# A change to a kernel

A Trainium2 kernel in raw Bass. Each change is traced through the code before it is run; then its result is given, and at the end why.

## The inputs

From the reference program:

~~~python
kernel_name = 'mk_gnn_resnorm_d4_gnn_r8_7e25ef'
~~~

The reference program's inputs, by name, type and shape:

~~~text
x: float32 [6250, 64]
src: int32 [206250]
dst: int32 [206250]
edge_attr_32: float32 [206250, 32]
edge_weight: float32 [206250]
edge_weight_n2: float32 [206250]
L0_gnn_W_low: float32 [64, 64]
L0_gnn_W_high: float32 [64, 64]
L0_gnn_W_mlp: float32 [64, 64]
L0_gnn_av_low: float32 [64, 1]
L0_gnn_av_high: float32 [64, 1]
L0_gnn_av_mlp: float32 [64, 1]
L0_gnn_att_vec: float32 [3, 3]
L1_gnn_u: float32 [16, 1]
L1_gnn_W1: float32 [97, 128]
L1_gnn_b1: float32 [128]
L1_gnn_W2: float32 [128, 64]
L1_gnn_b2: float32 [64]
L2_gnn_g: float32 [64, 256]
L2_gnn_mu: float32 [4, 2]
L2_gnn_sigma: float32 [4, 2]
L2_gnn_root: float32 [64, 64]
L2_gnn_bias: float32 [64]
L3_gnn_W1: float32 [64, 160]
L3_gnn_b1: float32 [64]
L3_gnn_W2: float32 [64, 64]
L3_gnn_b2: float32 [64]
L3_gnn_w_ih: float32 [192, 64]
L3_gnn_w_hh: float32 [192, 64]
L3_gnn_b_ih: float32 [192]
L3_gnn_b_hh: float32 [192]
~~~

## The kernel

This version passes the check below. Parts that the changes do not touch are left out, as marked.

~~~python
import concourse.bass as bass
from concourse import mybir
from contextlib import ExitStack
P = 128
CB = 32
BE = P * CB
SC = 10
SR = P * SC
NR = 4
SUB = 7
D = 64
F = 32
RW = F + 4
AT_DST, AT_LOW, AT_HIGH, AT_SRC = F, F + 1, F + 2, F + 3
HID = 128
W = 128
# ... lines 17 to 35 left out
    z.n, z.e, z.NBK, z.EP = n, e, blocks, blocks * BE
    z.NT, z.NP, z.NB = tiles, tiles * P, tiles // TB
# ... lines 38 to 46 left out
def at(g, size=1):
    return bass.ds(g * size, size)
# ... lines 49 to 64 left out
    def sb(name, shape, dt=fp32):
        return ctx.enter_context(nc.sbuf_tensor(name, shape, dt))
    def ps(name, shape, dt=fp32):
        return ctx.enter_context(nc.psum_tensor(name, shape, dt))
    def sem(name):
        return nc.alloc_semaphore(name)
    return sb, ps, sem
def setup(nc, z, k, a):
    NBK = z.NBK
    with ExitStack() as ctx:
        sb, ps, sem = make(nc, ctx)
# ... lines 76 to 103 left out
        x_in = sem("x_in")
# ... lines 105 to 118 left out
            def _(act):
                act.dma_start(src_g[:, :], a["src_rows"].rearrange("(g e) -> g e", g=NBK)).then_inc(rows_loaded, 16)
                act.dma_start(dst_i[:, :], a["dst_pc"]).then_inc(dst_loaded, 16)
                act.wait_ge(lo_ready, 1)
                act.dma_start(a["lo_d"], lo_b[:, :]).then_inc(lo_out, 16)
                act.wait_ge(lo_out, 16)
# ... lines 125 to 196 left out
def placing(nc, z, k, a):
    NT, NBK, HC = z.NT, z.NBK, CB // 2
    BK = 8
    with ExitStack() as ctx:
        sb, ps, sem = make(nc, ctx)
        row = [sb(f"row{j}", [P, CB, RW]) for j in range(3)]
# ... lines 203 to 216 left out
        grid = [sb(f"grid{j}", [P, NT, RW]) for j in range(3)]
        dst_f = sb("dst_f", [P, NT])
        drel = [sb(f"drel{j}", [P, NT]) for j in range(3)]
# ... lines 220 to 233 left out
        row_in = [sem(f"row_in{j}") for j in range(3)]
        rows_out = [sem(f"rows_out{j}") for j in range(3)]
        lo_in = sem("lo_in")
        grid_in = [sem(f"grid_in{j}") for j in range(3)]
# ... lines 238 to 241 left out
            sem(n) for n in ("hot_ready", "lo_hot_ready", "cum_ready", "upto_ready", "found_ready", "found_read",
                             "sec_ready", "tot_ready", "place_ready", "val_ready", "hot16_ready", "sub_done", "grid_used",
                             "drel_ready", "deg_ready", "ones16_set", "placing_starts"))
        NS = NT // SUB
        gv = a["pay_d"][0:z.grid_rows, :].rearrange("(b l s) w -> b l (s w)", l=P, s=NT)
# ... lines 247 to 253 left out
        with nc.Block() as block:
            @block.sync
            def _(sp):
                def load_grid(b, i, j):
                    sp.wait_ge(rows_out[j], i * (CB * 16) + CB * 16)
                    sp.sem_inc(starts, 1)
                    sp.wait_ge(grid_used, b + 1)
                    sp.sem_inc(starts, 1)
                    sp.dma_start(grid[j][:, :, :].rearrange("p s w -> p (s w)"),
                                 gv[at(b)].rearrange("b l w -> (b l) w")).then_inc(grid_in[j], 16)
# ... lines 264 to 279 left out
            def _(pool):
                def stage(b, i, j):
                    pool.wait_ge(filled[j], i * 32 + 32)
                    pool.wait_ge(row_in[j], i * 16 + 16)
                    pool.wait_ge(place_ready, b + 1)
                    pool.sem_inc(k.pool_steps, 1)
                    for c in range(CB):
                        pool.indirect_dma_start(a["pay_d"][:, :], bass.IndirectOffsetOnAxis(ap=place[j][:, c:c + 1], axis=0),
                                                row[j][:, c, :], None).then_inc(rows_out[j], 16)
                over_thirds(pool, NBK, stage)
            @block.scalar
            def _(act):
                sc = nc.scalar
                def keep(b, i, j):
                    act.wait_ge(drel_ready, b + 1)
                    act.dma_start(a["drel_d"][at(b)].rearrange("b p s -> (b p) s"), drel[j][:, :]).then_inc(drel_out[j], 16)
                    act.wait_ge(deg_ready, b + 1)
                    act.dma_start(a["deg_w_d"][at(b), :], deg_w[j][:, :]).then_inc(deg_out[j], 16)
                def mark(b, i, j):
                    for u in range(NS):
                        act.wait_ge(val_ready, b * NS + (u + 1))
                        sc.activation(hot16[u % 2][:, :], onehot[u % 2][:, :, :].rearrange("p s w -> p (s w)"),
                                      ACT.Copy).then_inc(hot16_ready, 1)
# ... lines 303 to 318 left out
            def _(pe):
                mm = nc.tensor.matmul
# ... lines 321 to 373 left out
            def _(dve):
# ... lines 375 to 392 left out
                def ranks(b):
                    for h in range(2):
                        part = slice(h * HC, (h + 1) * HC)
# ... lines 396 to 491 left out
def over_rounds(eng, z, k, body):
    thirds = z.NBK // 3
    rounds = n_rounds(eng, k)
# ... lines 495 to 502 left out
def over_triples(eng, z, k, prepare, finish):
    thirds = z.NBK // 3
    rounds = n_rounds(eng, k)
# ... lines 506 to 514 left out
def n_rounds(eng, k):
    return eng.value_load(k.counts_i[0:1, 0:1], min_val=1, max_val=NR)
# ... lines 517 to 522 left out
def layer0_rest(nc, z, k, a):
    NBK = z.NBK
    with ExitStack() as ctx:
        sb, ps, sem = make(nc, ctx)
        row = [sb(f"r0_row{j}", [P, SC, RW]) for j in range(3)]
# ... lines 528 to 546 left out
        row_in = [sem(f"r0_row_in{j}") for j in range(3)]
        x_in = [sem(f"r0_x_in{j}") for j in range(3)]
# ... lines 549 to 551 left out
        with nc.Block() as block:
            @block.sync
            def _(sp):
                sp.dma_start(deg_w[:, :], a["deg_w_d"].rearrange("(a g) w -> a (g w)", a=1)).then_inc(deg_in, 16)
                def body(n, m, b, j, r):
                    sp.wait_ge(free, n + 1)
                    sp.sem_inc(k.sync_steps, 1)
                    sp.dma_start(row[j][:, :, :].rearrange("p c w -> p (c w)"),
                                 sv[bass.ds(b * NR + r, 1)].rearrange("k p w -> (k p) w")).then_inc(row_in[j], 16)
                    sp.dma_start(zv[at(b)], a["none"]).then_inc(cleared, 16)
                    sp.dma_start(dv[at(b)], a["far"]).then_inc(cleared, 16)
                over_rounds(sp, z, k, body)
                sp.dma_start(a["drel_d"][NR * NBK].rearrange("p s -> (p s)"), a["far"][0, 0:P * z.NT]).then_inc(cleared, 16)
                rounds = n_rounds(sp, k)
# ... lines 566 to 571 left out
            def _(pool):
                def body(n, m, b, j, r):
                    pool.wait_ge(row_in[j], m * 16 + 16)
                    pool.sem_inc(k.pool_steps, 1)
                    for c in range(SC):
                        pool.indirect_dma_start(xs[j][:, c, :], None, a["x"][:, :],
                                                bass.IndirectOffsetOnAxis(ap=row[j][:, c, AT_SRC:AT_SRC + 1].bitcast(i32), axis=0)
                                                ).then_inc(x_in[j], 16)
                over_rounds(pool, z, k, body)
            @block.scalar
            def _(act):
                count = n_windows(act, k)
                def body(n, m, b, j, r):
                    before = windows_before(act, z, k, m)
                    with act.Fori(0, count) as w:
                        act.wait_ge(onehot_ready[j], before + m + w + 1)
                        nc.scalar.activation(hot16[j][:, :], onehot[j][:, :, :].rearrange("p c w -> p (c w)"),
                                             ACT.Copy).then_inc(hot16_ready[j], 1)
                over_rounds(act, z, k, body)
            @block.tensor
            def _(pe):
                mm = nc.tensor.matmul
# ... lines 594 to 685 left out
def layer0_nodes(nc, z, k, a):
    with ExitStack() as ctx:
        sb, ps, sem = make(nc, ctx)
# ... lines 689 to 705 left out
        consts_in, x_in, staged, mm, relu, feats, sig, logit, expd, eps_in, eps_out, done = (
# ... lines 707 to 811 left out
        sb, ps, sem = make(nc, ctx)
# ... lines 813 to 822 left out
    NT = z.NT
    with ExitStack() as ctx:
        sb, ps, sem = make(nc, ctx)
# ... lines 826 to 836 left out
            def _(pe):
                nc.tensor.matmul(below[:, :], k.after[:, :], k.cnt_sec[:, :], start=True, stop=True).then_inc(sums, 1)
                nc.tensor.matmul(total[:, :], k.ones[:, :], k.cnt_sec[:, :], start=True, stop=True).then_inc(sums, 1)
            @block.gpsimd
            def _(pool):
                pool.iota(steps_i[:, :], pattern=[[4096, z.pairs]], base=3 * 2048, channel_multiplier=0).then_inc(iotas, 1)
                pool.iota(trash_i[:, :], pattern=[[P, 3 * SC]], base=z.SR4, channel_multiplier=1).then_inc(iotas, 1)
# ... lines 844 to 874 left out
def layer1_scatter(nc, z, k, a):
    NT = z.NT
    with ExitStack() as ctx:
        sb, ps, sem = make(nc, ctx)
        row = [sb(f"s_row{j}", [P, SC, RW]) for j in range(3)]
        place = [sb(f"s_place{j}", [P, SC], i32) for j in range(3)]
        nothing = sb("s_nothing", [P, 4 * RW])
# ... lines 882 to 889 left out
        ident_b = sb("s_ident_b", [P, P], bf16)
# ... lines 891 to 897 left out
        turned = ps("s_turned", [P, 2, 1024], bf16)
        cum = ps("s_cum", [P, 512])
        found = ps("s_found", [P, 512])
        row_in = [sem(f"s_row_in{j}") for j in range(3)]
# ... lines 902 to 908 left out
        with nc.Block() as block:
# ... lines 910 to 921 left out
                def body(n, m, b, j, r):
                    sp.wait_ge(rows_out[j], m * (SC * 16) + 16)
                    sp.sem_inc(k.sync_steps, 1)
                    sp.dma_start(row[j][:, :, :].rearrange("p c w -> p (c w)"),
                                 sv[bass.ds(b * NR + r, 1)].rearrange("k p w -> (k p) w")).then_inc(row_in[j], 16)
                over_rounds(sp, z, k, body)
            @block.gpsimd
            def _(pool):
# ... lines 930 to 936 left out
                def body(n, m, b, j, r):
                    pool.wait_ge(place_ready, n + 1)
                    pool.sem_inc(k.pool_steps, 1)
                    for c in range(SC):
                        pool.indirect_dma_start(a["sorted_d"][:, :], bass.IndirectOffsetOnAxis(ap=place[j][:, c:c + 1], axis=0),
                                                row[j][:, c, :], None).then_inc(rows_out[j], 16)
                over_rounds(pool, z, k, body)
                rounds = pool.value_load(k.counts_i[0:1, 0:1], min_val=1, max_val=NR)
# ... lines 945 to 948 left out
            def _(act):
                sc = nc.scalar
                def body(n, m, b, j, r):
                    act.wait_ge(keys_ready, n + 1)
                    sc.activation(keys[:, :, :], key[:, :].unsqueeze(2).to_broadcast([P, SC, P]), ACT.Copy).then_inc(bc_in, 1)
                    act.wait_ge(turned_ready, n + 1)
                    sc.activation(lo_hot[:, 0:8 * P], turned[:, 0, :], ACT.Copy).then_inc(lo_hot_ready, 1)
                    sc.activation(lo_hot[:, 8 * P:SC * P], turned[:, 1, 0:2 * P], ACT.Copy).then_inc(lo_hot_ready, 1)
                over_rounds(act, z, k, body)
            @block.tensor
            def _(pe):
                mm = nc.tensor.matmul
# ... lines 961 to 1033 left out
def layer1_scan(nc, z, k, a):
    TU = 4
    S = TU * P
    with ExitStack() as ctx:
        sb, ps, sem = make(nc, ctx)
# ... lines 1039 to 1052 left out
        laid, key_laid, turned, keys_ready, same_ready, cut_ready, scanned, back_ready, st_ready, starts = (
            sem(n) for n in ("laid_out", "key_laid_out", "turned", "keys_ready", "same_ready", "cut_ready", "scanned", "back_ready", "st_ready", "store_starts"))
        with nc.Block() as block:
            @block.sync
            def _(sp):
                pairs = scan_pairs(sp, z, k)
                def step(j, b):
                    wait(sp, laid, j - 1)
                    wait(sp, key_laid, j - 1)
                    sp.sem_inc(starts, 1)
                    for q in range(4):
                        sp.dma_start(ld[b][:, q, :], quarter(a["sorted_d"], z, pairs, q, j)).then_inc(ld_in[b], 16)
                over_pairs(sp, pairs, step)
# ... lines 1066 to 1146 left out
            def _(dve):
                v = nc.vector
                def step(j, b):
# ... lines 1150 to 1153 left out
                    first = isinstance(j, int) and j == 0
# ... lines 1155 to 1161 left out
def layer1_nodes(nc, z, k, a):
    Z = 3 * F + 2
    with ExitStack() as ctx:
        sb, ps, sem = make(nc, ctx)
# ... lines 1166 to 1190 left out
        with nc.Block() as block:
            @block.sync
            def _(sp):
                sp.dma_start(w1[0:Z - 1, :], a["L1_gnn_W1"]).then_inc(consts_in, 16)
                sp.dma_start(w1[Z - 1:Z, :], a["L1_gnn_b1"].rearrange("(a h) -> a h", a=1)).then_inc(consts_in, 16)
                sp.dma_start(w2[:, :], a["L1_gnn_W2"]).then_inc(consts_in, 16)
                sp.dma_start(b2[:, :], a["L1_gnn_b2"].rearrange("(a h) -> a h", a=1).to_broadcast([P, D])).then_inc(consts_in, 16)
                sp.dma_start(u[:, :], a["L1_gnn_u"][0:1, :].to_broadcast([P, 1])).then_inc(consts_in, 16)
                pairs = scan_pairs(sp, z, k)
                for q in range(3):
                    sp.dma_start(edge[:, q, :], quarter(a["scan_d"], z, pairs, q + 1, -1)[P - 1:P, 3 * 2 * F:4 * 2 * F]
                                 .to_broadcast([P, 2 * F])).then_inc(edge_in, 16)
            @block.gpsimd
            def _(pool):
                for t in range(z.NT):
                    pool.indirect_dma_start(ends[:, t, :], None, a["scan_d"][:, :],
                                            bass.IndirectOffsetOnAxis(ap=k.end_i[:, t:t + 1], axis=0)).then_inc(ends_in, 16)
            @block.vector
            def _(dve):
# ... lines 1210 to 1228 left out
                def features(b):
# ... lines 1230 to 1233 left out
                    for q in range(4):
                        part = ends[:, at(b, TB), :] if q == 3 else edge[:, q, :].unsqueeze(1).to_broadcast([P, TB, 2 * F])
# ... lines 1236 to 1294 left out
        sb, ps, sem = make(nc, ctx)
# ... lines 1296 to 1304 left out
def layer2_tables(nc, z, k, a):
    with ExitStack() as ctx:
        sb, ps, sem = make(nc, ctx)
# ... lines 1308 to 1319 left out
        with nc.Block() as block:
            @block.sync
            def _(sp):
                sp.dma_start(mu[:, :, :], a["L2_gnn_mu"].unsqueeze(0).to_broadcast([P, 4, 2])).then_inc(consts_in, 16)
                sp.dma_start(sigma[:, :, :], a["L2_gnn_sigma"].unsqueeze(0).to_broadcast([P, 4, 2])).then_inc(consts_in, 16)
                sp.wait_ge(xg_ready, 2)
                sp.dma_start(a["xg_d"].rearrange("(t p) w -> p t w", p=P), xg[:, :, :]).then_inc(xg_out, 16)
                sp.wait_ge(xg_out, 16)
            @block.gpsimd
            def _(pool):
                pool.tensor_copy(xg[:, :, 0:D], k.x[:, :].rearrange("p (t d) -> p t d", d=D)).then_inc(xg_ready, 1)
            @block.scalar
            def _(act):
# ... lines 1333 to 1336 left out
                def keep(b, s):
                    source = left[b % 2] if s else scaled[b % 2][:, :, :, :].rearrange("p t k d -> p (t k d)")
                    nc.scalar.activation(k.y[s][:, b * TB:(b + 1) * TB, :].rearrange("p t w -> p (t w)"), source[:, :],
                                         ACT.Copy).then_inc(part_ready, 1)
# ... lines 1341 to 1348 left out
            def _(dve):
# ... lines 1350 to 1382 left out
                def rest(b, s, source):
                    part = k.y[s][:, b * TB:(b + 1) * TB, :].rearrange("p t w -> p (t w)")
                    dve.wait_ge(part_ready, 3 * b + s + 1)
                    v.tensor_tensor(left[b % 2][:, :], source, part, ALU.subtract).then_inc(left_ready, 1)
# ... lines 1387 to 1394 left out
def layer2_edges(nc, z, k, a):
    NBK, NT = z.NBK, z.NT
    NS = NT // SUB
    with ExitStack() as ctx:
        sb, ps, sem = make(nc, ctx)
        row = [sb(f"g_row{j}", [P, SC, RW]) for j in range(3)]
        xs = [sb(f"g_x{j}", [P, SC, D + 4]) for j in range(3)]
        drel = [sb(f"g_drel{j}", [P, NT]) for j in range(3)]
        val = sb("g_val", [P, SC, 4, D])
        hot = [sb(f"g_hot{u}", [P, SUB, W], bf16) for u in range(NS)]
# ... lines 1405 to 1409 left out
        win_s = ps("g_win_s", [P, 2, 512])
        row_in = [sem(f"g_row_in{j}") for j in range(3)]
        drel_in = [sem(f"g_drel_in{j}") for j in range(3)]
# ... lines 1413 to 1418 stand in the diff
            def _(sp):
                def load_drel(n, j):
                    sp.dma_start(drel[j][:, :], a["drel_d"][at(n)].rearrange("n p s -> (n p) s")).then_inc(drel_in[j], 16)
                def body(n, m, b, j, r):
                    sp.wait_ge(free, n + 1)
                    sp.sem_inc(k.sync_steps, 1)
                    load_drel(n, j)
                    sp.dma_start(row[j][:, :, :].rearrange("p c w -> p (c w)"),
                                 sv[bass.ds(b * NR + r, 1)].rearrange("k p w -> (k p) w")).then_inc(row_in[j], 16)
                over_rounds(sp, z, k, body)
                rounds = n_rounds(sp, k)
                sp.wait_ge(free, rounds * NBK + 1)
                sp.sem_inc(k.sync_steps, 1)
                load_drel(rounds * NBK, 0)
            @block.gpsimd
            def _(pool):
                def body(n, m, b, j, r):
                    pool.wait_ge(row_in[j], m * 16 + 16)
                    pool.sem_inc(k.pool_steps, 1)
                    for c in range(SC):
# ... lines 1439 to 1441 left out
                        pool.indirect_dma_start(xs[j][:, c, :], None, a["xg_d"][:, :],
                                                bass.IndirectOffsetOnAxis(ap=row[j][:, c, AT_SRC:AT_SRC + 1].bitcast(i32), axis=0)
                                                ).then_inc(x_in[j], 16)
                over_rounds(pool, z, k, body)
            @block.tensor
            def _(pe):
                mm = nc.tensor.matmul
                count = n_windows(pe, k)
                def body(n, m, b, j, r):
                    before = windows_before(pe, z, k, n)
                    pe.wait_ge(fast_read, n + 1)
                    for u in range(NS):
                        pe.wait_ge(hot_ready, n * NS + (u + 1))
                        for s in range(SUB):
                            t = u * SUB + s
                            for h in range(2):
                                for q in range(3):
# ... lines 1459 to 1464 stand in the diff
                        for c in range(SC):
                            for h in range(2):
                                last = mm(win_s[:, h, 0:WS], val[:, c, 2 * h:2 * h + 2, :].rearrange("p k d -> p (k d)"),
# ... lines 1468 to 1473 stand in the diff
                dve.sem_inc(free, 3)
                dve.sem_inc(fast_read, 1)
                dve.sem_inc(hot_used, NS)
                def hots(n, m, j):
                    dve.wait_ge(drel_in[j], m * 16 + 16)
                    for u in range(NS):
                        dve.wait_ge(hot_used, n * NS + (u + 1))
                        v.tensor_tensor(hot[u][:, :, :], k.iota[:, :].unsqueeze(1).to_broadcast([P, SUB, W]),
                                        drel[j][:, u * SUB:(u + 1) * SUB].unsqueeze(2).to_broadcast([P, SUB, W]),
                                        ALU.is_equal).then_inc(hot_ready, 1)
# ... lines 1484 to 1487 left out
                def second(n, m, b, j):
                    dve.wait_ge(row_in[j], m * 16 + 16)
# ... lines 1490 to 1493 left out
                    dve.wait_ge(x_in[j], m * (SC * 16) + SC * 16)
# ... lines 1495 to 1521 left out
def layer2_nodes(nc, z, k, a):
    with ExitStack() as ctx:
        sb, ps, sem = make(nc, ctx)
# ... lines 1525 to 1535 left out
        consts_in, staged, turned, xt_ready, mm, products_read, eps_in, eps_out, done = (
# ... lines 1537 to 1539 left out
        with nc.Block() as block:
            @block.sync
            def _(sp):
                gv = a["L2_gnn_g"].rearrange("i (h two d) -> two i h d", h=2, two=2)
                for two in range(2):
                    sp.dma_start(g_w[two * D:(two + 1) * D, :, :], gv[two]).then_inc(consts_in, 16)
                sp.dma_start(root_w[:, :], a["L2_gnn_root"]).then_inc(consts_in, 16)
                sp.dma_start(bias[:, :], a["L2_gnn_bias"].rearrange("(a h) -> a h", a=1).to_broadcast([P, D])).then_inc(consts_in, 16)
# ... lines 1548 to 1586 left out
            def _(dve):
                v = nc.vector
                dve.wait_ge(consts_in, 16 * 4)
                with dve.Fori(0, z.NB) as b:
                    dve.drain()
                    dve.wait_ge(mm, b + 1)
                    part = lambda kk: pb[:, kk, 0:TB * D].rearrange("p (t d) -> p t d", d=D)
# ... lines 1594 to 1612 left out
        sb, ps, sem = make(nc, ctx)
# ... lines 1614 to 1617 left out
def layer3_tables(nc, z, k, a):
    with ExitStack() as ctx:
        sb, ps, sem = make(nc, ctx)
# ... lines 1621 to 1629 left out
        consts_in, staged, turned, xt_ready, products, pq_ready, one_set, zero_out, pq_out = (
# ... lines 1631 to 1637 left out
        with nc.Block() as block:
# ... lines 1639 to 1659 left out
            def _(dve):
# ... lines 1661 to 1665 left out
                for b in range(z.NB):
                    part, q = parts[b % 2], k.pq[:, b * TB:(b + 1) * TB, D:2 * D]
# ... lines 1668 to 1677 left out
                    v.tensor_copy(part[:, :, 2, :], left[:, :, :]).then_inc(parts_ready, 1)
            @block.scalar
            def _(act):
                sc = nc.scalar
                for b in range(z.NB):
                    wait(act, turned, b)
                    sc.activation(xs[:, :], k.x[:, b * TB * D:(b + 1) * TB * D], ACT.Copy).then_inc(staged, 1)
                    act.wait_ge(turned, b + 1)
                    wait(act, products, b)
                    for h, (t0, t1_) in enumerate(halves):
                        sc.activation(xt[0:D, t0 * P:t1_ * P], xt_ps[:, h, 0:(t1_ - t0) * P], ACT.Copy).then_inc(xt_ready, 1)
                    act.wait_ge(products, b + 1)
                    for h, (t0, t1_) in enumerate(halves):
                        sc.activation(k.pq[:, b * TB + t0:b * TB + t1_, :],
                                      pq_ps[:, h, 0:(t1_ - t0) * P].rearrange("p (t d) -> p t d", d=P), ACT.Copy).then_inc(pq_ready, 1)
            @block.tensor
            def _(pe):
                pe.wait_ge(consts_in, 16 * 3)
                pe.wait_ge(one_set, 3)
                for b in range(z.NB):
# ... lines 1698 to 1702 left out
                    last.then_inc(turned, 1)
# ... lines 1704 to 1709 left out
def layer3_edges(nc, z, k, a):
    NBK, NT = z.NBK, z.NT
    NS = NT // SUB
    SA = 4
    SB = SUB - SA
    LAG = 3
# ... lines 1716 to 1731 stand in the diff
        parts = [sb(f"m_parts{u}", [P, SUB, 4 * D], bf16) for u in range(RING)]
# ... lines 1733 to 1751 stand in the diff
                             "m_pre_ready", "m_added", "m_hi_ready", "m_left_ready", "m_mid_ready", "m_lo_ready", "m_hid_used", "m_fast_ready", "m_turned_s", "m_copied_s",
                             "m_pre_s_ready", "m_added_s", "m_hid_s_ready", "m_onehot_ready", "m_win_ready", "m_kept", "m_row_kept"))
        sv = sec_view(z, a)
        gv = a["pay_d"][0:z.grid_rows, :].rearrange("(b l s) w -> b l (s w)", l=P, s=NT)
        with nc.Block() as block:
            @block.sync
            def _(sp):
                sp.wait_ge(consts_set, 1)
                for c in range(SA):
# ... lines 1761 to 1784 stand in the diff
                    pool.wait_ge(row_in[j], m * 16 + 16)
                    pool.sem_inc(k.pool_steps, 1)
                    for c in range(SC):
# ... lines 1788 to 1790 left out
                        pool.indirect_dma_start(ps_x[j][:, c, :], None, a["from_src_d"][:, :],
                                                bass.IndirectOffsetOnAxis(ap=row[j][:, c, AT_SRC:AT_SRC + 1].bitcast(i32), axis=0)
                                                ).then_inc(x_in[j], 16)
                        pool.indirect_dma_start(qs_x[j][:, c, :], None, a["from_dst_d"][:, :],
                                                bass.IndirectOffsetOnAxis(ap=row[j][:, c, AT_DST:AT_DST + 1].bitcast(i32), axis=0)
                                                ).then_inc(x_in[j], 16)
                over_rounds(pool, z, k, body)
            @block.tensor
            def _(pe):
                mm, turn = nc.tensor.matmul, nc.tensor.transpose
                count = n_windows(pe, k)
# ... lines 1802 to 1820 stand in the diff
                        mm(out[:, first * D:(first + size) * D], ea_t[u % 2][0:size * F, o:o + P], w_four[0:size * F, 0:size * D],
# ... lines 1822 to 1832 stand in the diff
                    for s in range(SUB):
                        end = u == NS - 1 and s == SUB - 1
                        def high():
                            return mm(win[:, :], parts[u % RING][:, s, 0:2 * D], hot[u][:, s, :], start=(u == 0 and s == 0), stop=end)
                        def low():
                            return mm(win[:, :], parts[u % RING][:, s, 2 * D:4 * D], hot[u][:, s, :], start=False, stop=False)
# ... lines 1839 to 1845 left out
                def turn_second(n, m, j):
                    pe.wait_ge(row_kept, n + 1)
                    pe.wait_ge(added_s, n + 1)
                    for t in range(3):
                        c = slice(t * SA, min((t + 1) * SA, SC))
                        size = (c.stop - c.start) * F
                        last = turn(pre_s[0:size, 0, t * P:(t + 1) * P], ea_row[:, t * SA * F:t * SA * F + size], k.ident[:, :])
                    last.then_inc(turned_s, 1)
                def before_relu_second(n):
                    pe.wait_ge(copied_s, n * 2 + 2)
                    pe.wait_ge(added_s, n + 1)
                    for t in range(3):
                        size = min((t + 1) * SA, SC) - t * SA
                        o = (t % 2) * SA * D
                        last = mm(pre_s[:, t // 2, o:o + size * D], ea_s[0:size * F, t * P:(t + 1) * P], w_four[0:size * F, 0:size * D],
                                  start=True, stop=True)
# ... lines 1862 to 1868 stand in the diff
                        if u + 1 < NS:
                            turn_in(n, j, u + 1)
                        before_relu(n, j, u)
# ... lines 1872 to 1877 left out
                    with pe.Fori(0, count) as w:
                        pe.wait_ge(hid_s_ready, n + 1)
                        pe.wait_ge(onehot_ready, before + n + w + 1)
                        for c in range(SC):
                            last = mm(win_s[:, :], hid_s[:, c * D:(c + 1) * D], onehot[:, c, :], start=(c == 0), stop=(c == SC - 1))
# ... lines 1883 to 1885 left out
                over_rounds(pe, z, k, body)
            @block.scalar
            def _(act):
                sc = nc.scalar
# ... lines 1890 to 1896 stand in the diff
                def high(n, u):
                    act.wait_ge(added, n * NS + (u + 3))
                    act.wait_ge(hid_used, n * NS + (u + (NS - 1 if u < LAG else NS + 2 - RING)))
                    sc.activation(parts[u % RING][:, :, 0:D], hid[u % 3][:, :].rearrange("p (s d) -> p s d", d=D), ACT.Relu).then_inc(hi_ready, 1)
# ... lines 1901 to 1910 stand in the diff
                    for u in range(NS):
                        if u + 1 < NS:
                            copies(n, u + 1)
                        if u == 1:
                            act.wait_ge(row_in[j], m * 16 + 16)
# ... lines 1916 to 1922 stand in the diff
                            sc.activation(ea_s[0:2 * F, 2 * P:3 * P], pre_s[0:2 * F, 0, 2 * P:3 * P], ACT.Copy).then_inc(copied_s, 1)
                        if u == 5:
                            act.wait_ge(added_s, n + 2)
                            sc.activation(hid_s[:, :], hid_s[:, :], ACT.Relu).then_inc(hid_s_ready, 1)
# ... lines 1927 to 1929 left out
                    middle(n, NS - 1)
                over_rounds(act, z, k, body)
            @block.vector
# ... lines 1933 to 1939 stand in the diff
                dve.sem_inc(fast_ready, 1)
                dve.sem_inc(added_s, 1)
                dve.sem_inc(added, 2)
                def bf_hot(n, j, u):
                    v.tensor_tensor(hot[u][:, :, :], k.iota[:, :].unsqueeze(1).to_broadcast([P, SUB, W]),
                                    drel[j][:, u * SUB:(u + 1) * SUB].unsqueeze(2).to_broadcast([P, SUB, W]),
                                    ALU.is_equal).then_inc(hot_ready, 1)
                def add_src(n, u):
                    dve.wait_ge(pre_ready, n * NS + (u + NS + 2))
                    v.tensor_tensor(hid[u % 3][:, :].rearrange("p (s d) -> p s d", d=D),
                                    pre[u % 2][:, 0:SUB * D].rearrange("p (s d) -> p s d", d=D),
                                    k.pq[:, u * SUB:(u + 1) * SUB, 0:D], ALU.add).then_inc(added, 1)
                def take_high(n, u):
                    dve.wait_ge(hi_ready, n * NS + (u + 1))
                    v.scalar_tensor_tensor(left[u % RING][:, :].rearrange("p (s d) -> p s d", d=D),
                                           hid[u % 3][:, :].rearrange("p (s d) -> p s d", d=D), 0.0,
                                           parts[u % RING][:, :, 0:D], ALU.max, ALU.subtract).then_inc(left_ready, 1)
                def take_middle(n, u):
                    dve.wait_ge(mid_ready, n * NS + (u + 1))
                    v.tensor_tensor(parts[u % RING][:, :, 2 * D:3 * D], left[u % RING][:, :].rearrange("p (s d) -> p s d", d=D),
                                    parts[u % RING][:, :, D:2 * D], ALU.subtract).then_inc(lo_ready, 1)
                def expand():
                    v.tensor_tensor(onehot[:, :, :], k.steps[:, :].unsqueeze(1).to_broadcast([P, SC, WS]),
                                    rel[:, :].unsqueeze(2).to_broadcast([P, SC, WS]), ALU.is_equal)
                    dve.drain().then_inc(onehot_ready, 1)
                def second(n, m, b, j):
                    dve.wait_ge(row_in[j], m * 16 + 16)
                    v.tensor_copy(dst_f[:, :], row[j][:, :, AT_DST].bitcast(i32))
                    v.tensor_scalar(cols[:, :], k.shift[:, :], k.base[0:1, at(b)], float(z.NP), ALU.add, ALU.min)
                    dve.drain()
                    v.tensor_scalar(rel[:, :], dst_f[:, :], k.base[:, at(b)], None, ALU.subtract)
                    dve.drain()
# ... lines 1972 to 1980 stand in the diff
                def body(n, m, b, j, r):
                    before = windows_before(dve, z, k, n)
                    base = dve.value_load(k.base_i[0:1, at(b)], min_val=0, max_val=z.n)
                    nxt, nj = n + 1, (j + 1) % 3
                    for u in range(NS):
# ... lines 1986 to 1990 left out
                        if u == LAG:
                            dve.wait_ge(drel_in[nj], (m + (j == 2)) * 16 + 16)
# ... lines 1993 to 1995 left out
                        else:
                            bf_hot(nxt, nj, u - LAG)
                        if u == 1:
# ... lines 1999 to 2009 stand in the diff
                    take_middle(n, NS - 1)
                    with dve.Fori(0, count) as w:
                        col = dve.value_load(cols[0:1, bass.ds(w, 1)], min_val=0, max_val=z.NP)
# ... lines 2013 to 2018 left out
                    v.tensor_tensor(k.acc0[:, bass.ds(base, W)], win[:, :], k.acc0[:, bass.ds(base, W)], ALU.add).then_inc(fast_ready, 1)
# ... lines 2020 to 2022 left out
def layer3_nodes(nc, z, k, a):
    GT = 4 * D
    with ExitStack() as ctx:
        sb, ps, sem = make(nc, ctx)
# ... lines 2027 to 2043 left out
        (consts_in, ones_set, staged, turned, copied, summed, gates_ready, rz_ready, n_ready, n_done, eps_in, eps_out, done) = (
            sem(n) for n in ("n_consts", "n_ones", "n_staged", "n_turned", "n_copied", "n_summed", "gates_ready", "rz_ready",
                             "n_ready", "n_done", "n_var_ready", "n_std_ready", "x4_ready"))
        halves = ((0, 4), (4, TB))
        with nc.Block() as block:
            @block.sync
            def _(sp):
                sp.dma_start(w2[0:D, :], a["L3_gnn_W2"]).then_inc(consts_in, 16)
                sp.dma_start(w2[D:2 * D, :], a["L3_gnn_W2"]).then_inc(consts_in, 16)
                sp.dma_start(deg[:, :], a["deg_d"].rearrange("(a n) -> a n", a=1)).then_inc(consts_in, 16)
                sp.dma_start(w_ih[0:D, :], a["L3_gnn_w_ih"]).then_inc(consts_in, 16)
                sp.dma_start(w_hh[0:D, :], a["L3_gnn_w_hh"]).then_inc(consts_in, 16)
                sp.dma_start(b2[:, :], a["L3_gnn_b2"].rearrange("(a h) -> a h", a=1)).then_inc(consts_in, 16)
                sp.dma_start(w_ih[D:D + 1, :], a["L3_gnn_b_ih"].rearrange("(a h) -> a h", a=1)).then_inc(consts_in, 16)
                sp.dma_start(w_hh[D:D + 1, :], a["L3_gnn_b_hh"].rearrange("(a h) -> a h", a=1)).then_inc(consts_in, 16)
# ... lines 2059 to 2065 left out
            def _(act):
                sc = nc.scalar
                def stage(b):
                    sc.activation(xs[:, :], k.x[:, at(b, TB * D)], ACT.Copy).then_inc(staged, 1)
                    sc.activation(hs[:, :], k.acc0[:, at(b, TB * P)], ACT.Copy).then_inc(staged, 1)
                    sc.activation(dg[:, :], deg[:, at(b, TB * P)], ACT.Copy).then_inc(staged, 1)
                def copies(b):
                    act.wait_ge(turned, b + 1)
# ... lines 2074 to 2147 left out
        sb, ps, sem = make(nc, ctx)
# ... lines 2149 to 2152 left out
            def _(sp):
                sp.dma_start(out[0:full * P, :].rearrange("(t p) d -> p t d", p=P),
                             k.x[:, 0:full * D].rearrange("p (t d) -> p t d", d=D)).then_inc(out_done, 16)
                if rest:
                    sp.dma_start(out[full * P:z.n, :], k.x[0:rest, full * D:(full + 1) * D]).then_inc(out_done, 16)
                sp.wait_ge(out_done, 16 + 16 * (rest > 0))
def build(nc, n, e, a, out, stop=None):
    z = sizes(n, e)
    with ExitStack() as ctx:
        sb, ps, sem = make(nc, ctx)
# ... lines 2163 to 2167 left out
        k.ident = sb("ident", [P, P])
        k.before = sb("before", [P, P])
        k.after = sb("after", [P, P])
        k.iota = sb("iota", [P, P])
        k.steps = sb("steps_ws", [P, WS])
        k.iota_p = sb("iota_p", [P, 1])
# ... lines 2174 to 2179 left out
        k.win_at = sb("win_at", [1, NR * z.NBK], i32)
        k.shift = sb("shift", [1, MW])
        k.cnt_dst = sb("cnt_dst", [P, z.NT])
        k.cnt_src = sb("cnt_src", [P, z.NT])
        k.cnt_sec = sb("cnt_sec", [P, z.NT])
# ... lines 2185 to 2195 stand in the diff
        a["deg_d"] = dram("deg_d", (z.NP,))
        a["xg_d"] = dram("xg_d", (z.NP, D + 4))
        a["from_src_d"] = dram("from_src_d", (z.NP, D))
        a["from_dst_d"] = dram("from_dst_d", (z.NC, D))
        a["parts_d"] = dram("parts_d", (z.NC, 3 * D), bf16)
# ... lines 2201 to 2272 left out
~~~

## The check

Each version is built for the chip and then run in the instruction-level simulator with its race detector on. The run must end, and the outputs must be finite and agree with the reference within bounds. A version can fail by a data race, a semaphore race, a deadlock, NaN or inf, wrong values, a read of memory that it has not written, or a refusal by the build. The simulator fills memory that was never written with NaN and refuses most reads of bytes that still belong to an earlier tile.

## Change 1, to the kernel above

~~~diff
--- before.py
+++ after.py
@@ -1413,6 +1413,10 @@
         x_in = [sem(f"g_x_in{j}") for j in range(3)]
         free, hot_ready, hot_used, fast_ready, fast_read, onehot_ready, win_ready = (
             sem(n) for n in ("g_free", "g_hot_ready", "g_hot_used", "g_fast_ready", "g_fast_read", "g_onehot_ready", "g_win_ready"))
+        turned, copied = sem("g_drel_turned"), sem("g_drel_copied")
+        stored = [sem(f"g_drow_stored{j}") for j in range(3)]
+        drow = [sb(f"g_drow{j}", [z.NT, P], bf16) for j in range(3)]
+        drel_t = ps("g_drel_t", [P, 512])[0:z.NT, 0:P]
         sv = sec_view(z, a)
         with nc.Block() as block:
             @block.sync
@@ -1459,6 +1463,11 @@
                                     last = mm(win[:, h, 0:W], k.y[q][:, t, h * P:(h + 1) * P], hot[u][:, s, :],
                                               start=(t == 0 and q == 0), stop=(t == NT - 1 and q == 2))
                         last.then_inc(hot_used, 1)
+                        if u == 3:
+                            pe.wait_ge(drel_in[j], m * 16 + 16)
+                            pe.wait_ge(copied, n + 1)
+                            pe.sem_inc(k.act_steps, 1)
+                            nc.tensor.transpose(drel_t[:, :], drel[j][:, :], k.ident[:, :]).then_inc(turned, 1)
                     pe.sem_inc(fast_ready, 1)
                     with pe.Fori(0, count) as w:
                         pe.wait_ge(onehot_ready, before + n + w + 1)
@@ -1468,6 +1477,22 @@
                                           onehot[:, c, :], start=(c == 0), stop=(c == SC - 1))
                         last.then_inc(win_ready, 1)
                 over_rounds(pe, z, k, body)
+            @block.scalar
+            def _(act):
+                act.sem_inc(copied, 1)
+                for j in range(3):
+                    act.sem_inc(stored[j], 16)
+                def body(n, m, b, j, r):
+                    act.wait_ge(turned, n + 1)
+                    act.wait_ge(stored[j], m * 16 + 16)
+                    nc.scalar.activation(drow[j][:, :], drel_t[:, :], ACT.Copy).then_inc(copied, 1)
+                    act.wait_ge(copied, n + 2)
+                    act.dma_start(a["drow_d"][at(n)].rearrange("n s p -> (n s) p"), drow[j][:, :]).then_inc(stored[j], 16)
+                over_rounds(act, z, k, body)
+                rounds = n_rounds(act, k)
+                for j in range(3):
+                    act.wait_ge(stored[j], rounds * (NBK // 3 * 16) + 16)
+                    act.sem_inc(k.act_steps, 1)
             @block.vector
             def _(dve):
                 v = nc.vector
@@ -1716,16 +1741,15 @@
     RING = LAG + 1
     with ExitStack() as ctx:
         sb, ps, sem = make(nc, ctx)
-        grid = [sb(f"m_grid{j}", [P, NT, RW]) for j in range(3)]
+        grid = sb("m_grid", [P, NT, RW])
         drel = [sb(f"m_drel{j}", [P, NT]) for j in range(3)]
         row = [sb(f"m_row{j}", [P, SC, RW]) for j in range(3)]
         q_win = [sb(f"m_q_win{j}", [W, 3 * D], bf16) for j in range(3)]
         ps_x = [sb(f"m_from_src{j}", [P, SC, D]) for j in range(3)]
         qs_x = [sb(f"m_from_dst{j}", [P, SC, D]) for j in range(3)]
         w_four = sb("m_w_four", [P, SA * D])
-        ident_b = sb("m_ident_b", [P, P], bf16)
         hot = [sb(f"m_hot{u}", [P, SUB, W], bf16) for u in range(NS)]
-        hot_t = [sb(f"m_hot_t{u}", [W, SUB * P], bf16) for u in range(2)]
+        hot_t = [sb(f"m_hot_t{j}", [W, NT * P], bf16) for j in range(3)]
         ea_t = [sb(f"m_ea_t{u}", [P, 2 * P]) for u in range(2)]
         hid = [sb(f"m_hid{u}", [P, SUB * D]) for u in range(3)]
         left = [sb(f"m_left{u}", [P, SUB * D]) for u in range(RING)]
@@ -1733,19 +1757,20 @@
         ea = [sb(f"m_ea{j}", [P, NT * F]) for j in range(3)]
         ea_row = sb("m_ea_row", [P, SC * F])
         ea_s = sb("m_ea_s", [P, 3 * P])
-        both = sb("m_both", [P, SC * D])
         hid_s = sb("m_hid_s", [P, SC * D])
         onehot = sb("m_onehot", [P, SC, WS])
         dst_f = sb("m_dst_f", [P, SC])
         rel = sb("m_rel", [P, SC])
         cols = sb("m_cols", [1, MW], i32)
-        turn_ps = ps("m_turn_ps", [W, 1024], bf16)
         ea_ps = ps("m_ea_ps", [P, 512])
         pre = [ps(f"m_pre{u}", [P, 512]) for u in range(2)]
         pre_s = ps("m_pre_s", [P, 2, 512])
         win = ps("m_win", [P, 512])[:, 0:W]
         win_s = ps("m_win_s", [P, 512])[0:D, 0:WS]
-        grid_in, drel_in, row_in, x_in, q_in = ([sem(f"m_{what}_in{j}") for j in range(3)] for what in ("grid", "drel", "row", "x", "q"))
+        drel_in, row_in, x_in, q_in = ([sem(f"m_{what}_in{j}") for j in range(3)] for what in ("drel", "row", "x", "q"))
+        grid_in = sem("m_grid_in")
+        drow_in = [sem(f"m_drow_in{j}") for j in range(3)]
+        marked = sem("m_marked")
         (consts_in, consts_set, free, hot_ready, turned, copied, pre_ready, added, hi_ready, left_ready, mid_ready, lo_ready, hid_used, fast_ready,
          turned_s, copied_s, pre_s_ready, added_s, hid_s_ready, onehot_ready, win_ready, kept, row_kept) = (
             sem(n) for n in ("m_consts_in", "m_consts_set", "m_free", "m_hot_ready", "m_turned", "m_copied",
@@ -1761,24 +1786,30 @@
                     sp.dma_start(w_four[c * F:(c + 1) * F, c * D:(c + 1) * D], a["L3_gnn_W1"][2 * D:2 * D + F, :]).then_inc(consts_in, 16)
                 def load_drel(n, j):
                     sp.dma_start(drel[j][:, :], a["drel_d"][at(n)].rearrange("n p s -> (n p) s")).then_inc(drel_in[j], 16)
-                def load_grid(b, j):
-                    sp.dma_start(grid[j][:, :, :].rearrange("p s w -> p (s w)"),
-                                 gv[at(b)].rearrange("b l w -> (b l) w")).then_inc(grid_in[j], 16)
+                def load_drow(n, j):
+                    sp.dma_start(hot_t[j][:, :], a["drow_d"][at(n)].rearrange("n s p -> n (s p)").to_broadcast([W, NT * P])).then_inc(drow_in[j], 16)
+                def load_grid(n, b):
+                    sp.wait_ge(kept, n + 1)
+                    sp.sem_inc(k.sync_steps, 1)
+                    sp.dma_start(grid[:, :, :].rearrange("p s w -> p (s w)"),
+                                 gv[at(b)].rearrange("b l w -> (b l) w")).then_inc(grid_in, 16)
                 def body(n, m, b, j, r):
                     base = sp.value_load(k.base_i[0:1, at(b)], min_val=0, max_val=z.n)
                     sp.wait_ge(free, n + 1)
                     sp.sem_inc(k.sync_steps, 1)
                     load_drel(n, j)
+                    load_drow(n, j)
                     sp.dma_start(row[j][:, :, :].rearrange("p c w -> p (c w)"),
                                  sv[bass.ds(b * NR + r, 1)].rearrange("k p w -> (k p) w")).then_inc(row_in[j], 16)
-                    load_grid(b, j)
                     sp.dma_start(q_win[j][:, :], a["parts_d"][bass.ds(base, W), :]).then_inc(q_in[j], 16)
+                    load_grid(n, b)
                 over_rounds(sp, z, k, body)
                 rounds = n_rounds(sp, k)
                 sp.wait_ge(free, rounds * NBK + 1)
                 sp.sem_inc(k.sync_steps, 1)
                 load_drel(rounds * NBK, 0)
-                load_grid(0, 0)
+                load_drow(0, 0)
+                load_grid(rounds * NBK, 0)
             @block.gpsimd
             def _(pool):
                 def body(n, m, b, j, r):
@@ -1802,19 +1833,18 @@
                 pe.sem_inc(pre_ready, NS + 1)
                 pe.sem_inc(hid_used, NS + 1)
                 pe.sem_inc(pre_s_ready, 1)
-                pe.wait_ge(consts_set, 2 + RING)
+                pe.wait_ge(consts_set, 1 + RING)
                 pe.wait_ge(consts_in, 16 * SA)
                 def turn_in(n, j, u):
-                    pe.wait_ge(hot_ready, n * NS + (u + 1))
-                    pe.wait_ge(copied, n * (3 * NS) + (3 * u + 1))
-                    for s in range(SUB):
-                        turn(turn_ps[:, s * P:(s + 1) * P], hot[u][:, s, :], ident_b[:, :])
+                    pe.wait_ge(copied, n * (2 * NS) + (2 * u + 1 if u else 3))
                     o = (u % 2) * 2 * P
                     first, second = u * SUB * F, (u * SUB + SA) * F
                     turn(ea_ps[:, o:o + P], ea[j][:, first:first + SA * F], k.ident[:, :])
                     turn(ea_ps[0:SB * F, o + P:o + 2 * P], ea[j][:, second:second + SB * F], k.ident[:, :]).then_inc(turned, 1)
                 def before_relu(n, j, u):
-                    pe.wait_ge(copied, n * (3 * NS) + (3 * u + 4))
+                    pe.wait_ge(copied, n * (2 * NS) + (2 * u + 5))
+                    if u == 0:
+                        pe.wait_ge(marked, n + 1)
                     pe.wait_ge(added, n * NS + (u + 1))
                     out = pre[u % 2]
                     for first, size, o in ((0, SA, 0), (SA, SB, P)):
@@ -1822,11 +1852,12 @@
                            start=True, stop=False)
                         for s in range(first, first + size):
                             for q in range(3):
-                                last = mm(out[:, s * D:(s + 1) * D], hot_t[u % 2][:, s * P:(s + 1) * P],
+                                last = mm(out[:, s * D:(s + 1) * D], hot_t[j][:, (u * SUB + s) * P:(u * SUB + s + 1) * P],
                                           q_win[j][:, q * D:(q + 1) * D], start=False,
                                           stop=(q == 2 and s == first + size - 1))
                     last.then_inc(pre_ready, 1)
                 def reduce(n, u):
+                    pe.wait_ge(hot_ready, n * NS + (u + 1))
                     pe.wait_ge(lo_ready, n * NS + (u + 1))
                     if u == 0:
                         pe.wait_ge(fast_ready, n + 1)
@@ -1862,7 +1893,7 @@
                     last.then_inc(pre_s_ready, 1)
                 def body(n, m, b, j, r):
                     before = windows_before(pe, z, k, n)
-                    pe.wait_ge(kept, n + 1)
+                    pe.wait_ge(kept, n + 2)
                     pe.wait_ge(q_in[j], m * 16 + 16)
                     turn_in(n, j, 0)
                     for u in range(NS):
@@ -1890,7 +1921,6 @@
                 def copies(n, u):
                     act.wait_ge(turned, n * NS + (u + 1))
                     act.wait_ge(pre_ready, n * NS + (u + NS))
-                    sc.activation(hot_t[u % 2][:, :], turn_ps[:, 0:SUB * P], ACT.Copy).then_inc(copied, 1)
                     o = (u % 2) * 2 * P
                     sc.activation(ea_t[u % 2][:, 0:P], ea_ps[:, o:o + P], ACT.Copy).then_inc(copied, 1)
                     sc.activation(ea_t[u % 2][0:SB * F, P:2 * P], ea_ps[0:SB * F, o + P:o + 2 * P], ACT.Copy).then_inc(copied, 1)
@@ -1901,10 +1931,11 @@
                 def middle(n, u):
                     act.wait_ge(left_ready, n * NS + (u + 1))
                     sc.activation(parts[u % RING][:, :, D:2 * D], left[u % RING][:, :].rearrange("p (s d) -> p s d", d=D), ACT.Copy).then_inc(mid_ready, 1)
-                def keep(m, j):
-                    act.wait_ge(grid_in[j], m * 16 + 16)
-                    sc.activation(ea[j][:, :].rearrange("p (s f) -> p s f", f=F), grid[j][:, :, 0:F], ACT.Copy).then_inc(kept, 1)
-                act.sem_inc(copied, 1)
+                def keep(n, j):
+                    act.wait_ge(grid_in, n * 16 + 16)
+                    sc.activation(ea[j][:, :].rearrange("p (s f) -> p s f", f=F), grid[:, :, 0:F], ACT.Copy).then_inc(kept, 1)
+                act.sem_inc(copied, 3)
+                act.sem_inc(kept, 1)
                 keep(0, 0)
                 def body(n, m, b, j, r):
                     copies(n, 0)
@@ -1916,7 +1947,7 @@
                             act.wait_ge(pre_s_ready, n + 1)
                             sc.activation(ea_row[:, :].rearrange("p (c f) -> p c f", f=F), row[j][:, :, 0:F], ACT.Copy).then_inc(row_kept, 1)
                         if u == 6:
-                            keep(m + (j == 2), (j + 1) % 3)
+                            keep(n + 1, (j + 1) % 3)
                         if u == 3:
                             act.wait_ge(turned_s, n + 1)
                             sc.activation(ea_s[:, 0:2 * P], pre_s[:, 0, 0:2 * P], ACT.Copy).then_inc(copied_s, 1)
@@ -1933,7 +1964,6 @@
             def _(dve):
                 v = nc.vector
                 v.memset(w_four[:, :], 0.0).then_inc(consts_set, 1)
-                v.tensor_copy(ident_b[:, :], k.ident[:, :]).then_inc(consts_set, 1)
                 for part in parts:
                     v.memset(part[:, :, 3 * D:4 * D], 0.0).then_inc(consts_set, 1)
                 dve.sem_inc(free, 3)
@@ -1972,9 +2002,12 @@
                     expand()
                 def second_sum(n, m, j):
                     dve.wait_ge(x_in[j], m * (2 * SC * 16) + 2 * SC * 16)
-                    v.tensor_tensor(both[:, :], ps_x[j][:, :, :].rearrange("p c d -> p (c d)"),
-                                    qs_x[j][:, :, :].rearrange("p c d -> p (c d)"), ALU.add)
+                    v.tensor_tensor(ps_x[j][:, :, :], ps_x[j][:, :, :], qs_x[j][:, :, :], ALU.add)
                 count = n_windows(dve, k)
+                def mark(n, m, j):
+                    dve.wait_ge(drow_in[j], m * 16 + 16)
+                    v.tensor_scalar(hot_t[j][:, :], hot_t[j][:, :], k.iota_p[:, 0:1], None, ALU.is_equal).then_inc(marked, 1)
+                mark(0, 0, 0)
                 dve.wait_ge(drel_in[0], 16)
                 for u in range(NS - LAG):
                     bf_hot(0, 0, u)
@@ -1999,11 +2032,14 @@
                             second(n, m, b, j)
                         if u == 3:
                             second_sum(n, m, j)
+                        if u == 5:
+                            mark(nxt, m + (j == 2), nj)
                         if u == 4:
                             dve.drain()
                             dve.wait_ge(pre_s_ready, n + 2)
                             for h, part in ((0, slice(0, 8 * D)), (1, slice(8 * D, SC * D))):
-                                v.tensor_tensor(hid_s[:, part], pre_s[:, h, 0:part.stop - part.start], both[:, part], ALU.add)
+                                v.tensor_tensor(hid_s[:, part], pre_s[:, h, 0:part.stop - part.start],
+                                                ps_x[j][:, :, :].rearrange("p c d -> p (c d)")[:, part], ALU.add)
                             dve.drain().then_inc(added_s, 1)
                     take_high(n, NS - 1)
                     take_middle(n, NS - 2)
@@ -2185,11 +2221,13 @@
         k.cnt_grid = sb("cnt_grid", [P, z.NT])
         k.sync_steps = sem("sync_steps")
         k.pool_steps = sem("pool_steps")
+        k.act_steps = sem("act_steps")
         dram = lambda name, shape, dt=fp32: nc.dram_tensor(name, shape, dt).ap()
         a["span_d"] = dram("span_d", (z.NBK, 2))
         a["lo_d"] = dram("lo_d", (z.NBK, BE), bf16)
         a["pay_d"] = dram("pay_d", (z.grid_rows + z.sec_rows, RW))
         a["drel_d"] = dram("drel_d", (NR * z.NBK + 1, P, z.NT))
+        a["drow_d"] = dram("drow_d", (NR * z.NBK, z.NT, P), bf16)
         a["deg_w_d"] = dram("deg_w_d", (z.NBK, W))
         a["sorted_d"] = dram("sorted_d", (z.SR4 + 3 * SR, RW))
         a["scan_d"] = dram("scan_d", (z.scan_rows, 2 * F))
~~~

### Trace

1. Hunks in diff order.
 - layer2_edges: new semaphores `turned`, `copied`, `stored[3]`, SBUF `drow[3]` [NT,128] bf16, PSUM `drel_t` in a tensor of its own ([P,512], one bank).
 - layer2 PE: at `u == 3` an fp32 transpose of `drel[j]`.
 - layer2 ACT: new program that copies to `drow` and stores to `drow_d`.
 - layer3 allocations: one `grid`, three `hot_t[j]` [W, NT*P]; `ident_b`, `both`, `turn_ps` removed; `drow_in`, `marked` added.
 - layer3 SP: `load_drow` added, `load_grid` now waits `kept`.
 - layer3 PE: `turn_in` loses the hot transposes, and its `copied` threshold changes; `before_relu` waits `marked`; `reduce` gains the `hot_ready` wait.
 - layer3 ACT: two copies per `u`, `copied` seeded 3, `kept` seeded 1.
 - layer3 DVE: `mark`, and the in-place sum in `ps_x`.
 - build: `act_steps`, `drow_d`.

2. Layer 2 handshake. `copied` starts at 1. Trip n=0: PE needs `copied` ≥ 1, transposes, `turned`=1. ACT passes `turned` ≥ 1 and `stored[0]` ≥ 16 (seeded), copies, `copied`=2, then passes `act.wait_ge(copied, n + 2)` and stores. Trip n=3 (j=0, m=1) needs `stored[0]` ≥ 32, the full count of the n=0 store. The last trip ends at `rounds * (NBK // 3 * 16) + 16`, which matches. `act_steps` is raised by two engines, but no printed line waits on it.

3. Can the n+3 load overwrite `drel[j]` under the transpose? Matmuls complete in program order, so the `hot_used` increments of u=4 and later come after the transpose. The DVE builds the next hots only at `dve.wait_ge(hot_used, n * NS + (u + 1))`. The line raising `free` is left out; nothing printed breaks the order.

4. Legality and values. The transpose has fp32 input, output and identity, output [NT,128], in its own bank beside the open `win` group. Integers up to 256 are exact in bf16, and larger ones round to 256 or more, so no false match with 0..127 arises. `hot_t[w, s*P+p] = (drel[p,s]==w)` equals the former transposed one-hot. `tensor_scalar` with an fp32 [P,1] scalar is allowed, and its output lies exactly on its input.

5. DRAM coverage. `drow_d` rows 0 to rounds*NBK-1 are stored, and ACT waits for all three stores. Layer 3 reads those rows, and row 0 again at the end through `load_drow(0, 0)`. No unwritten row is read.

6. Single `grid`. `kept` starts at 1, and `keep(0,0)` makes it 2. `load_grid(0)` needs 1. `load_grid(1)` needs 2, so `keep(0)` has read. PE body n needs `kept` ≥ n+2, i.e. `keep(n)`. Is there a cycle? Load n waits for `keep(n-1)`, done in ACT body n-2 at `u == 6`, which does not need load n. The last load needs rounds*NBK+1, reached by the `keep` for the last real body. No cycle appears.

7. `hot_t` lifetime. `mark(0,0,0)` waits `drow_in[0]` ≥ 16 and gives `marked`=1; PE body 0 waits 1. In body n at `u == 5` the next slot is marked, with `m + (j == 2)`. Reload n+3 waits `free` ≥ n+4, the same guard as `q_win[j]`, read by the same matmuls. The final mark has its load too.

8. DVE and constants. `consts_set` gets 1+RING increments, and PE waits for 1+RING. `second_sum` writes `ps_x[j]` at u=3; the u=4 branch drains before reading it. The `hot_ready` wait removed from `turn_in` reappears in `reduce`, before the first read of `hot[u]`.

9. `copied` in layer 3. Old form: seed 1, three per `u`, `turn_in(u)` waits 3u+1, meaning copies 0..u-1 are complete. New form: seed 3, two per `u`; completion of copies 0..u-1 is 3+2u. `turn_in(u)` for u ≥ 1 waits only 2u+1, meaning copies 0..u-2. For u=0 it waits 3, all copies of the previous body. `before_relu(u)` waits 2u+5 = 3+2(u+1), i.e. copies(u) done.

10. Does this weaker wait leave two accesses unordered? First trip: `turn_in(0)` passes with 3, writes columns 0..255, `turned`=1. The loop at u=0 calls `turn_in(1)` next, waiting `copied` ≥ 3, already true; it writes columns 256..511. ACT meanwhile passes `turned` ≥ 1 and `pre_ready` ≥ NS (seeded NS+1) and reads `ea_ps[:, o:o + P]` at o=0. Nothing orders that read against `turn_in(1)`.

11. The byte ranges are disjoint, so by bytes alone there is no conflict. Yet `ea_ps = ps("m_ea_ps", [P, 512])` is 2048 bytes per partition: one bank. The Trainium skill's PSUM page states that TensorE writing and ScalarE reading one bank × quadrant at once raise a collision even at disjoint columns, and that colliding reads mostly get wrong data. Here both sides cover all 128 partitions, so the quadrants coincide.

12. Does another wait separate them? Between the two calls the only printed statements are `for u in range(NS):` and `if u + 1 < NS:`, and `before_relu(n, j, u)`, which waits for the copies, comes after `turn_in(u+1)`. Middle trip u=3: `turn_in(4)` waits 9 = copies 0..2, while copies(3) may be reading. Trip u=5: `turn_in(6)` waits 13 = copies 0..4, while copies(5) may be reading. The old threshold closed this window; the new one opens it in every body.

13. Space. PSUM in layer 3 falls by one bank. `hot_t` grows, two grids, `both` and `ident_b` go; NT and the shared tensors are unseen, so no total can be formed.

14. Weighing. The new `drow`, `hot_t`, `grid` and `ps_x` chains close. The open point is PE transposing into `ea_ps` while ACT copies from the other half of the same bank, possible from the first body. It is a PSUM bank conflict that nothing orders, so a data race is the forecast. The remaining doubt is whether the detector judges PSUM by bank or by bytes.

Verdict before the run: it fails with a data race (chance of passing: 36 in 100).

### Result

The version failed with a data race.

~~~text
PsumBankConflict: PSUM bank conflict (core 0): Activation READ(m_ea_ps) and the earlier PE WRITE(m_ea_ps) both use PSUM bank 0, partitions 0-31, and nothing orders them: the earlier instruction is PE instruction #30648 and engine Activation is only synchronized with PE instructions through #30646.
Prior Instruction I-16272 :  PE Matmult out=[dt.float32@m_ea_ps_set+384:[[512, 96], [1, 128]]] in=[dt.float32@ident_set:[[128, 128], [1, 128]], dt.float32@m_ea0_set+352:[[1568, 128], [1, 96]]] start_tensor_calc=True stop_tensor_calc=True is_transpose=True tile_size=(128, 128) tile_position=(0, 0)  update:S[m_turned]++1
Current Instruction I-19911 : ACT Activation wait:S[m_pre_ready]>=R[Activation_tmp_19908] out=[dt.float32@m_ea_t0_set:[[256, 128], [1, 128]]] in=[dt.float32@m_ea_ps_set:[[512, 128], [1, 128]], 0, 1, 0] func=ActivationFunctionType.Copy  update:S[m_copied]++1
~~~

## Trying a fix

Step 10 found it: `m_ea_ps_set+384` with `m_ea0_set+352` is the second transpose of `turn_in(1)`, and the Activation read at offset 0 is the first copy of `copies(0)`. The threshold must be 2u+3, counting copies 0..u-1 above the seed of 3.

~~~diff
--- before.py
+++ after.py
@@ -1837,5 +1837,5 @@
                 pe.wait_ge(consts_in, 16 * SA)
                 def turn_in(n, j, u):
-                    pe.wait_ge(copied, n * (2 * NS) + (2 * u + 1 if u else 3))
+                    pe.wait_ge(copied, n * (2 * NS) + (2 * u + 3))
                     o = (u % 2) * 2 * P
                     first, second = u * SUB * F, (u * SUB + SA) * F
~~~

`turn_in(u+1)` now needs 2u+5, the end of `copies(u)`, so PE cannot write the bank while ACT reads either half. No cycle forms: `copies(u)` needs only `turn_in(u)` and `before_relu` through u-1, all issued earlier. At u=0 the value stays 3. Buffers and increments are unchanged. The remaining risk is a fault hidden behind this one, in the left-out `free` lines or the new `mark` and `grid` chains. Chance of passing: 80 in 100.

The patched version passed the check.

The run confirms that 2u+3 closes the conflict and shows no second fault; the patched version was not run on a chip. The patch cures it, giving up the overlap of `turn_in(u+1)` with `copies(u)`. The forecast's "`before_relu` through u-1" is false: `pre_ready`, seeded NS+1, asks only through u-2. Putting the odd half of `ea_ps` in another bank is an alternative.

## Why change 1 failed

The rule that decides the case is the Trainium skill's, from its PSUM page: a TensorE write and a ScalarE read in one bank and quadrant at once raise `PSUM_COLLISION`, and the read mostly returns wrong data, disjoint columns included. A chip is exposed too, though this was not run on one.

Before the change, `turn_in` waited for `3 * u + 1` with a seed of 1 and three copies per `u`. That covered copies 0..u-1, so ACT had finished with the bank before PE wrote its other half.

The trace in hindsight. The forecast was right. Step 9's recount and steps 10 to 12 decided it, and step 10 named the very pair that the run reported.

One detail is too broad. Step 11 says "both sides cover all 128 partitions"; that holds for `turn_in`'s first transpose, but its second, the write reported, covers SB*F = 3*32 = 96. Partitions 0-31 still overlap, so the finding stands.

The result settles step 14's doubt: the checker judges by bank, since columns 0..127 and 384..511 share no bytes. Step 3 left the line raising `free` unseen, and step 13 formed no space total. The patched version's pass removes the doubt that the remaining chains fail in the simulator.

To carry over. When a change lowers a semaphore threshold so a producer can run one step ahead, recount what that value proves complete. Where it no longer orders two engines' accesses to PSUM, they must lie in different banks or different quadrants, not merely in different columns; otherwise keep a wait that orders them, as the patch does.
